# A change to a kernel

A Trainium2 kernel in raw Bass. Each change is traced through the code before it is run; then its result is given, and at the end why.

## The inputs

The reference program's inputs, by name, type and shape:

~~~text
x: float32 [3125, 128]
src: int32 [100000]
dst: int32 [100000]
edge_type_4: int32 [100000]
edge_weight: float32 [100000]
L0_gnn_W1w: float32 [128, 128]
L0_gnn_W1b: float32 [128]
L0_gnn_U1w: float32 [128, 128]
L0_gnn_U1b: float32 [128]
L0_gnn_W2w: float32 [128, 128]
L0_gnn_W2b: float32 [128]
L0_gnn_U2w: float32 [128, 128]
L0_gnn_U2b: float32 [128]
L0_gnn_W3w: float32 [128, 128]
L0_gnn_W3b: float32 [128]
L0_gnn_U3w: float32 [128, 128]
L0_gnn_U3b: float32 [128]
L0_gnn_bn_g: float32 [128]
L0_gnn_bn_b: float32 [128]
L0_gnn_m_w0: float32 [128, 128]
L0_gnn_m_b0: float32 [128]
L0_gnn_m_bng: float32 [128]
L0_gnn_m_bnb: float32 [128]
L0_gnn_m_w1: float32 [128, 128]
L0_gnn_m_b1: float32 [128]
L1_gnn_W: float32 [4, 128, 128]
L1_gnn_attn_src: float32 [4, 4, 32]
L1_gnn_attn_dst: float32 [4, 4, 32]
L1_gnn_bias: float32 [128]
L1_gnn_ln_gamma: float32 [128]
L1_gnn_ln_beta: float32 [128]
L2_gnn_q_w: float32 [128, 128]
L2_gnn_q_b: float32 [128]
L2_gnn_k_w: float32 [128, 128]
L2_gnn_v_w: float32 [128, 128]
L2_gnn_out_w: float32 [128, 128]
L2_gnn_out_b: float32 [128]
L2_gnn_g1: float32 [128]
L2_gnn_b1: float32 [128]
L2_gnn_lin1_w: float32 [512, 128]
L2_gnn_lin1_b: float32 [512]
L2_gnn_lin2_w: float32 [128, 512]
L2_gnn_lin2_b: float32 [128]
L2_gnn_g2: float32 [128]
L2_gnn_b2: float32 [128]
L3_gnn_Wm: float32 [257, 128]
L3_gnn_bm: float32 [128]
L3_gnn_W1: float32 [256, 128]
L3_gnn_b1: float32 [128]
L3_gnn_W2: float32 [128, 128]
L3_gnn_b2: float32 [128]
~~~

## The kernel

This version passes the check below. Parts that the changes do not touch are left out, as marked.

~~~python
from contextlib import ExitStack, contextmanager
import concourse.bass as bass
from concourse import mybir
F32 = mybir.dt.float32
F16 = mybir.dt.float16
BF16 = mybir.dt.bfloat16
I32 = mybir.dt.int32
ALU = mybir.AluOpType
ACT = mybir.ActivationFunctionType
AX = mybir.AxisListType
P = 128
N, D, E = 3125, 128, 100000
# ... lines 13 to 15 left out
HALF = 14
BODY = 2 * HALF
TURNS = 28
T = BODY * TURNS
# ... lines 20 to 22 left out
RING = 4
LOOPS = T // (RING * HALF)
AHEAD = RING * HALF
assert T == LOOPS * RING * HALF
GROUP = 3
SIZES = [3, 2, 3, 2]
PER_HALF = len(SIZES)
GROUPS = 2 * PER_HALF
# ... lines 31 to 35 left out
SLOT = 132
# ... lines 37 to 46 left out
RH = REL * H1
H2, D2 = 8, 16
FF = 4
R1 = REL * D + 2 * RH
R2 = D + 2 * H2
HS = D + H1
# ... lines 53 to 73 left out
    eng.nop(nofuse=True)
# ... lines 75 to 77 left out
    def sem(name):
        sems.append(nc.alloc_semaphore(f"{of}_{name}"))
        return sems[-1]
# ... lines 81 to 83 left out
def lanes(rows):
    return rows[0:EP, :].rearrange("(p t) f -> p t f", p=P)
def allocate(nc, ctx):
    m = Memory()
    def sb(name, shape, dt=F32):
        return ctx.enter_context(nc.sbuf_tensor(name, shape, dt))
# ... lines 90 to 115 left out
    m.rows = sb("rows", [P, len(ROWS), D])
# ... lines 117 to 123 left out
    m.psum = ctx.enter_context(nc.psum_tensor("psum", [P, 8, 512], F32))
# ... lines 125 to 156 left out
def setup_phase(nc, m, I):
    with phase(nc, "setup_phase") as sem:
        A = Arena(m)
# ... lines 160 to 204 left out
        ps = m.psum
        WGROUPS = SLOTS // 4
        (S_DSTF, S_LOI, S_HII, S_LO, S_HI, S_PREV) = range(1, 7)
        with nc.Block() as block:
# ... lines 209 to 248 left out
            def _(eng):
# ... lines 250 to 261 left out
                eng.dma_start(m.rows2[EP:EP + 1, :], neutral[0:1, R1 - RH - D - H2:R1 - RH + H2]).then_inc(zeroed, 16)
                eng.dma_start(m.rows3[EP:EP + 1, :], neutral[0:1, R1:R1 + D]).then_inc(zeroed, 16)
                for rows, width in ((m.rows1, R1), (m.rows2, R2), (m.rows3, D)):
                    eng.dma_start(rows[EP + 1:EP + 1 + P, :], zeros[:, 0:width]).then_inc(zeroed, 16)
# ... lines 266 to 269 left out
            def _(eng):
# ... lines 271 to 276 left out
                with eng.Fori(0, TURNS) as i:
# ... lines 278 to 281 left out
                for r, name in enumerate(ROWS):
                    eng.dma_start(m.rows[:, r, :], I[name].partition_broadcast(P)).then_inc(l_small, 16)
# ... lines 284 to 308 left out
            def _(eng):
# ... lines 310 to 313 left out
                with eng.Fori(0, TURNS) as i:
# ... lines 315 to 345 left out
            def _(eng):
# ... lines 347 to 365 left out
                with eng.Fori(0, TURNS) as i:
# ... lines 367 to 373 left out
                def step(ins):
                    nonlocal n
                    n += 1
                    ins.then_inc(prep, 1)
# ... lines 378 to 432 left out
def layer0_edges(nc, m, I):
    with phase(nc, "layer0_edges") as sem:
        A = Arena(m)
# ... lines 436 to 441 left out
        rows = [A(GROUP, SLOT) for _ in range(GROUPS)]
# ... lines 443 to 452 left out
        ps = m.psum
# ... lines 454 to 457 left out
        carried = sem("x_carried")
# ... lines 459 to 476 left out
        with nc.Block() as block:
            @block.sync
            def _(eng):
# ... lines 480 to 486 left out
                with eng.Fori(0, TURNS - 1) as i:
                    hold(eng, carried, i * BODY + 2)
# ... lines 489 to 492 left out
                    hold(eng, carried, i * BODY + HALF + 2)
# ... lines 494 to 497 left out
                hold(eng, carried, (TURNS - 1) * BODY + 2)
# ... lines 499 to 506 left out
            def _(eng):
# ... lines 508 to 512 left out
                with eng.Fori(0, TURNS) as i:
                    for g in range(GROUPS):
                        eng.wait_ge(kept, i * GROUPS + g + 2)
                        eng.wait_ge(ranked, (i * GROUPS + g + 1) * 2 + 1)
                        for k in range(len(grouped(g))):
# ... lines 518 to 521 left out
                            eng.indirect_dma_start(out=m.tabs[j], out_offset=bass.IndirectOffsetOnAxis(ap=idx[g][:, k:k + 1], axis=0),
                                                   in_=rows[g][:, k, 0:D], in_offset=None, compute_op=ALU.add).then_inc(added[j], 16)
# ... lines 524 to 526 left out
            def _(eng):
# ... lines 528 to 533 left out
                eng.engine_nop().then_inc(carried, 1)
# ... lines 535 to 537 left out
                def name_rows(i, v):
# ... lines 539 to 543 left out
                    eng.scalar_tensor_tensor(out=repeat[:, 0:k], in0=rows[v][:, 0:k, D], scalar=order_floor, in1=of[:, TO_SPARE, cols],
# ... lines 545 to 559 left out
                def group(i, g, started):
# ... lines 561 to 563 left out
                    for s in grouped(g) + [placed(g)]:
                        j = s % HALF
                        prev = xr[h][:, j - 1, :] if j else xr[1 - h][:, HALF - 1, :]
                        eng.wait_ge(carried, i * BODY + s + 1)
                        eng.scalar_tensor_tensor(out=xr[h][:, j, :], in0=prev, scalar=keeps[:, s:s + 1], in1=xr[h][:, j, :],
                                                 op0=ALU.mult, op1=ALU.add).then_inc(carried, 1)
# ... lines 570 to 584 left out
                def turn(i, started):
                    eng.wait_ge(carried, i * BODY + 1)
                    if started:
                        hold(eng, ranked, (i * GROUPS - NAME_LAG) * 2 + 1)
                        hold(eng, hot_made, i * PLACED - HOT_LAG)
                        eng.tensor_copy(old_marks, marks).then_inc(staged, 1)
                    else:
                        eng.engine_nop().then_inc(staged, 1)
                    eng.wait_ge(staged, 5 * i + 1)
                    eng.tensor_copy(keeps, m.keep[:, bass.ds(i * BODY, BODY)]).then_inc(staged, 1)
                    eng.tensor_copy(marks[:, SRC, :], m.src[:, bass.ds(i * BODY, BODY)]).then_inc(staged, 1)
                    eng.wait_ge(staged, 5 * i + 3)
                    eng.tensor_scalar(marks[:, TO_SPARE, :], marks[:, SRC, :], -1.0, m.spare[:, 0:1], ALU.mult, ALU.add).then_inc(staged, 1)
                    eng.tensor_scalar(marks[:, CENTRED, :], marks[:, SRC, :], float(-HALF_N), None, ALU.add).then_inc(staged, 1)
                    eng.wait_ge(staged, 5 * i + 5)
                    for g in range(GROUPS):
                        group(i, g, started)
                turn(0, False)
                with eng.Fori(1, TURNS) as i:
                    turn(i, True)
                last = TURNS - 1
                rest(last, PAIRS - 1)
                for v in range(GROUPS - NAME_LAG, GROUPS):
                    name_rows(last, v)
                lowest(last, PAIRS - 1)
                for n in range(PLACED - HOT_LAG, PLACED):
                    one_hot(last, n)
            @block.tensor
            def _(eng):
# ... lines 614 to 627 left out
                def turn(i, started):
                    for g in range(GROUPS):
                        eng.wait_ge(eq_made, i * GROUPS + g + 2)
                        eng.wait_ge(weighed, i * BODY + grouped(g)[-1] + 2)
                        eng.wait_ge(kept, i * GROUPS + g + 1)
                        for k in range(len(grouped(g))):
                            t = eng.matmul(sums[:, k, 0:D + 1], eq[g % DEEP][:, k, :], xv[g % DEEP][:, k, 0:D + 1], start=True, stop=True)
                        t.then_inc(summed, 1)
                        if started or g >= PLACE_LAG:
                            place(i, g - PLACE_LAG)
                turn(0, False)
                with eng.Fori(1, TURNS) as i:
                    turn(i, True)
# ... lines 641 to 643 left out
            def _(eng):
# ... lines 645 to 647 left out
                def keep_rows(i, v):
# ... lines 649 to 652 left out
                    eng.activation(rows[v][:, 0:k, 0:D + 1], sums[:, 0:k, 0:D + 1], ACT.Copy).then_inc(kept, 1)
# ... lines 654 to 656 left out
                def turn(i, started):
                    eng.wait_ge(weighed, i * BODY + 1)
                    eng.activation(vals, m.val[:, bass.ds(i * BODY, BODY)], ACT.Copy).then_inc(vals_staged, 1)
                    eng.wait_ge(vals_staged, i + 1)
                    for g in range(GROUPS):
                        h, q = g // PER_HALF, g // 2
                        eng.wait_ge(summed, i * GROUPS + g + 1)
                        for k, s in enumerate(grouped(g)):
                            eng.wait_ge(carried, i * BODY + s + 2)
                            eng.activation(xv[g % DEEP][:, k, 0:D], xr[h][:, s % HALF, :], ACT.Copy, scale=vals[:, s:s + 1]).then_inc(weighed, 1)
                        s = placed(g)
                        eng.wait_ge(carried, i * BODY + s + 2)
                        if g % 2 == 0:
                            eng.wait_ge(put, i * PLACED + g + 2)
                        eng.activation(xp[q][:, g % 2, :], xr[h][:, s % HALF, :], ACT.Copy, scale=vals[:, s:s + 1]).then_inc(weighed, 1)
                        if g % 2:
                            eng.wait_ge(weighed, i * BODY + s + 2)
                            eng.activation(high[q], xp[q], ACT.Copy).then_inc(high_made, 1)
                        if started or g:
                            keep_rows(i, g - 1)
                        if g % 2 == 0 and (started or q):
                            middle(i, q - 1)
                turn(0, False)
                with eng.Fori(1, TURNS) as i:
                    turn(i, True)
# ... lines 682 to 684 left out
class Steps:
    def __init__(self, eng, sem, start=0):
        self.eng, self.sem, self.n = eng, sem, start
    def put(self, ins):
        ins.then_inc(self.sem, 1)
# ... lines 690 to 692 left out
    def then(self, ins):
        self.put(ins)
# ... lines 695 to 702 left out
def layer0_nodes(nc, m, I):
    with phase(nc, "layer0_nodes") as sem:
        A = Arena(m)
# ... lines 706 to 713 left out
        sd_b, scale, shift = A(1), A(1), A(1)
# ... lines 715 to 722 left out
        ps = m.psum
# ... lines 724 to 755 left out
        with nc.Block() as block:
# ... lines 757 to 780 left out
            def _(eng):
# ... lines 782 to 823 left out
                def turn(k):
                    eng.wait_ge(x_made, k + 1)
                    if k >= 2:
                        eng.wait_ge(x_k, k - 1)
                    for n, b in enumerate(range(*blocks(k))):
                        t = eng.transpose(ps[:, k % 2, n * P:(n + 1) * P], m.xN[:, b, :], m.ident[:, :])
                    t.then_inc(x_t, 1)
# ... lines 831 to 843 left out
                in_turns((second_map, None, None, turn, tables))
            @block.scalar
            def _(eng):
# ... lines 847 to 864 left out
                for k, (at, n) in enumerate(CHUNKS):
                    eng.activation(hT[:, at:at + n], oT[:, at:at + n], ACT.Relu, bias=shift, scale=scale).then_inc(h_made, 1)
# ... lines 867 to 872 left out
                for k, (at, n) in enumerate(CHUNKS):
                    eng.activation(h2T[:, at:at + n], gT[:, at:at + n], ACT.Relu, bias=shift, scale=scale).then_inc(h2_made, 1)
# ... lines 875 to 890 left out
            def _(eng):
# ... lines 892 to 899 left out
                v.then(eng.tensor_tensor(m.xN[:, :, :], m.xN[:, :, :], spread(m.rows[:, ROWS.index("L0_gnn_m_b1"), :], 1, [P, NB, D]), ALU.add))
# ... lines 901 to 913 left out
                def norm(var, root, scaled, g, b):
# ... lines 915 to 918 left out
                    v.then(eng.tensor_tensor(scale, sd_b, c(g), ALU.mult))
                    v.then(eng.tensor_tensor(sd_b, mv_b[:, 0:1], scale, ALU.mult))
# ... lines 921 to 965 left out
        self.before = before
# ... lines 967 to 969 left out
COLS = HALF + 1
def maxima_step(eng, step, resets, e, fwd, top, gap):
    n = fwd.shape[1] * COLS
    def flat(t):
        return t.rearrange("p a t -> p (a t)")
    if step == 0:
        return eng.tensor_copy(e[:, :, 0:1], fwd[:, :, HALF:COLS])
# ... lines 977 to 980 left out
    return eng.scalar_tensor_tensor(out=gap, in0=top, scalar=FLOOR, in1=e, op0=ALU.max, op1=ALU.subtract)
# ... lines 982 to 987 left out
def layer1_edges(nc, m, I):
    with phase(nc, "layer1_edges") as sem:
        A = Arena(m)
        states = A(2 * HALF * R1)
        rows = [states[:, h * HALF * R1:(h + 1) * HALF * R1].rearrange("p (t f) -> p t f", f=R1) for h in range(2)]
# ... lines 993 to 998 left out
        e, fwd, *top = ([m.xT[:, W + k * RH * COLS:W + (k + 1) * RH * COLS].rearrange("p (a t) -> p a t", t=COLS) for k in range(5)]
                        + [A(RH, COLS)])
        gap = [A(RH, COLS) for _ in range(2)]
        ex = [A(RH, COLS) for _ in range(2)]
        sums = [A(RH, COLS) for _ in range(2)]
# ... lines 1004 to 1007 left out
        all_keeps = [A(RH * COLS) for _ in range(2)]
        resets = [A(RH * COLS + 1) for _ in range(2)]
# ... lines 1010 to 1012 left out
        SUM, MAX = REL * D, REL * D + RH
# ... lines 1014 to 1016 left out
        exped, hot_made, masked, filled = sem("exponentials"), sem("relations_staged"), sem("features_apart"), sem("state_columns_filled")
# ... lines 1018 to 1023 left out
        def half(i, k):
            return (i + k // RING, k % RING)
# ... lines 1026 to 1033 left out
        def inner(t):
            return t[:, :, 1:COLS].rearrange("p a t -> p t a")
        with nc.Block() as block:
            @block.sync
            def _(eng):
                for c in range(2):
                    eng.dma_start(ed_all[:, c * T // 2:(c + 1) * T // 2, :], lanes(m.seg_dst)[:, c * T // 2:(c + 1) * T // 2, :]).then_inc(ed_in[c], 16)
                with eng.Fori(0, LOOPS) as i:
                    for k in range(RING):
                        hold(eng, summed, sums_before(i, k) + SUMS1)
                        hold(eng, filled, 2 * nth(i, k) + 4)
                        eng.dma_start(lanes(m.rows1)[:, edges(i, k), :], rows[k % 2]).then_inc(stored, 16)
# ... lines 1046 to 1048 left out
            def _(eng):
                eng.indirect_dma_start(out=ed_first, out_offset=None, in_=m.dst1,
                                       in_offset=bass.IndirectOffsetOnAxis(ap=m.lane_first[:, 0:1], axis=0)).then_inc(ed_first_in, 16)
                with eng.Fori(0, LOOPS) as i:
# ... lines 1053 to 1060 left out
            def _(eng):
                def over_heads(t):
                    return t[:, 0:RH * COLS].rearrange("p (a t) -> p a t", t=COLS)[:, :, 1:COLS]
# ... lines 1064 to 1068 left out
                def fill(k):
                    eng.activation(rows[k % 2][:, :, SUM:MAX], inner(sums[k % 2]), ACT.Copy).then_inc(filled, 1)
                    eng.activation(rows[k % 2][:, :, MAX:R1], inner(top[k]), ACT.Copy).then_inc(filled, 1)
# ... lines 1072 to 1078 left out
                def exponentials(i, k):
# ... lines 1080 to 1084 left out
                    eng.activation(ex[k % 2], gap[k % 2], ACT.Exp, scale=-1.0).then_inc(exped, 1)
                    stage_resets(*half(i, k + 2))
                def set_apart(i, k, ts):
                    for t in ts:
                        eng.wait_ge(summed, sums_before(i, k) - SUMS1 + OLD1 + t + 1)
                        for r in range(REL - (t < BY_DVE)):
                            eng.activation(apart[:, t, r * D:(r + 1) * D], feat[k][:, t, 0:D], ACT.Copy, scale=hot[k % 2][:, t, r:r + 1]).then_inc(masked, 1)
                def turn(i, last):
                    for k in range(RING):
                        eng.wait_ge(hot_made, nth(i, k) + 1)
                        eng.wait_ge(weighed, weighed_before(i, k) + 2)
                        set_apart(i, k, range(HALF // 2))
                        if k + 1 < RING or not last:
                            exponentials(*half(i, k + 1))
                        set_apart(i, k, range(HALF // 2, HALF))
                        hold(eng, summed, sums_before(i, k))
                        stage_keeps(*half(i, k + 1))
                        eng.wait_ge(rows_free, nth(i, k) + 1)
                        fill((k - 1) % RING)
                exponentials(0, 0)
                with eng.Fori(0, LOOPS - 1) as i:
                    turn(i, False)
                turn(LOOPS - 1, True)
                eng.wait_ge(summed, sums_before(LOOPS, 0))
                fill(RING - 1)
            @block.vector
            def _(eng):
# ... lines 1112 to 1136 left out
                f.then(eng.memset(rows[1][:, HALF - 1, :], 0.0))
                def score(i, k, step):
                    now = e[:, :, 1:COLS]
                    eng.wait_ge(scored, SCORES1 * nth(i, k) + step + 1)
                    if step == 0:
                        eng.wait_ge(landed[k], 16 * HALF * (i + 1))
                        eng.wait_ge(marks, nth(i, k) + 1)
                        ins = eng.tensor_tensor(score4, feat[k][:, :, D:HS], ed[:, edges(i, k), :], ALU.add)
                    elif step == 1:
                        ins = eng.scalar_tensor_tensor(out=score4, in0=score4, scalar=0.2, in1=score4, op0=ALU.mult, op1=ALU.max)
                    elif step == 2:
                        ins = eng.tensor_tensor(now.rearrange("p (r a) t -> p t r a", a=H1), spread(score4, 2, [P, HALF, REL, H1]),
                                                spread(m.other_rel[:, edges(i, k), :], 3, [P, HALF, REL, H1]), ALU.add)
                    else:
                        ins = maxima_step(eng, step - 3, resets[k % 2], e, fwd, top[k], gap[k % 2])
                    ins.then_inc(scored, 1)
                def weigh(i, k, step):
                    if step == 0:
                        eng.wait_ge(exped, nth(i, k) + 1)
                        eng.tensor_reduce(weight, ex[k % 2][:, :, 1:COLS].rearrange("p (r a) t -> p t a r", a=H1), AX.X, ALU.add).then_inc(weighed, 1)
# ... lines 1157 to 1165 left out
                def add_up(i, k, weighs=True, scores=True):
                    v = LoopSteps(eng, summed, sums_before(i, k))
                    h = k % 2
                    row, before = rows[h], rows[1 - h][:, HALF - 1, :]
                    eng.wait_ge(rows_free, nth(i, k) + 2)
                    eng.wait_ge(kept, 2 * nth(i, k) + 2)
                    v.put(eng.tensor_tensor(old.rearrange("p (a d) -> p a d", d=D1), before[:, 0:SUM].rearrange("p (a d) -> p a d", d=D1),
                                            ex[h][:, :, 0:1].broadcast_to([P, RH, D1]), ALU.mult))
                    v.wait()
                    v.then(eng.tensor_tensor(ex[h][:, :, 0], ex[h][:, :, 0], sums[1 - h][:, :, HALF], ALU.mult))
                    v.put(eng.tensor_tensor_scan(sums[h].rearrange("p a t -> p (a t)"), all_keeps[h], ex[h].rearrange("p a t -> p (a t)"), 0.0, ALU.mult, ALU.add))
                    for j in range(HALF):
# ... lines 1178 to 1181 left out
                        v.put(eng.scalar_tensor_tensor(out=row[:, j, 0:SUM], in0=row[:, j - 1, 0:SUM] if j else old, scalar=keeps[h][:, j:j + 1],
                                                       in1=apart[:, j, :], op0=ALU.mult, op1=ALU.add))
                        if scores and j < SCORES1:
                            score(*half(i, k + 2), j)
                        if weighs and j == BY_DVE:
                            weigh(*half(i, k + 1), 2)
                        if scores and j >= HALF - 2:
                            weigh(*half(i, k + 2), j - (HALF - 2))
# ... lines 1190 to 1198 left out
                with eng.Fori(0, LOOPS - 1) as i:
                    for k in range(RING):
                        add_up(i, k)
                for k in range(RING):
                    add_up(LOOPS - 1, k, weighs=k + 1 < RING, scores=k + 2 < RING)
                eng.wait_ge(filled, 2 * nth(LOOPS, 0) + 2)
                f.then(eng.tensor_copy(m.lane_end[:, 0:R1], rows[1][:, HALF - 1, :]))
def carry_sums(nc, m, states, chunks, heads):
    with phase(nc, f"carry_sums_{heads}") as sem:
        A = Arena(m)
        W, C, H, DH = chunks * P, chunks, heads, P // heads
        R = W + 2 * C * H
        wide = [A(3, P) for _ in range(C)]
        run = [A(3, P + 1) for _ in range(C)]
        ex = [A(2, P) for _ in range(C)]
# ... lines 1214 to 1218 left out
        ps = m.psum
# ... lines 1220 to 1222 left out
        exps_of, exped = sem("exponents"), sem("exponentials")
# ... lines 1224 to 1228 left out
        with nc.Block() as block:
# ... lines 1230 to 1250 left out
            def _(eng):
                for c in range(C):
                    eng.wait_ge(exps_of, c + 1)
                    eng.activation(ex[c], ex[c], ACT.Exp).then_inc(exped, 1)
                eng.wait_ge(merge_of, 1)
                eng.activation(dm, dm, ACT.Exp).then_inc(merge_exp, 1)
            @block.vector
            def _(eng):
# ... lines 1259 to 1269 left out
                for c in range(C):
                    eng.wait_ge(turned, c + 1)
                    v.then(eng.tensor_tensor_scan(run[c][:, 2, 1:P + 1], m.whole_neg[:, :], ps[:, c, 2 * P:3 * P], -BIG, ALU.add, ALU.max))
                    v.put(eng.tensor_tensor(ex[c][:, 1, :], ps[:, c, 2 * P:3 * P], run[c][:, 2, 1:P + 1], ALU.subtract))
                    v.then(eng.tensor_tensor(ex[c][:, 0, :], run[c][:, 2, 0:P], m.whole_neg[:, :], ALU.add))
                    v.then(eng.tensor_tensor(ex[c][:, 0, :], ex[c][:, 0, :], run[c][:, 2, 1:P + 1], ALU.subtract))
                    eng.engine_nop().then_inc(exps_of, 1)
                for c in range(C):
                    eng.wait_ge(exped, c + 1)
                    for k in range(2):
                        v.put(eng.tensor_tensor(add[c][:, k, :], ps[:, c, k * P:(k + 1) * P], ex[c][:, 1, :], ALU.mult))
                    v.wait()
                    for k in range(2):
                        v.put(eng.tensor_tensor_scan(run[c][:, k, 1:P + 1], ex[c][:, 0, :], add[c][:, k, :], 0.0, ALU.mult, ALU.add))
# ... lines 1284 to 1310 left out
def layer1_nodes(nc, m, I):
    with phase(nc, "layer1_nodes") as sem:
        A = Arena(m)
        SUM, MAX = REL * D, REL * D + RH
# ... lines 1315 to 1322 left out
        kv = [A(4, 2 * D) for _ in range(2)]
        ps = m.psum
        def r(name):
            return m.rows[:, ROWS.index(name), :]
# ... lines 1327 to 1334 left out
        expo, exped = sem("exponents"), sem("exponentials")
# ... lines 1336 to 1341 left out
        with nc.Block() as block:
# ... lines 1343 to 1354 left out
            def _(eng):
                for k in range(NCH):
                    b0, b1 = blocks(k)
                    eng.wait_ge(kv_made, 2 * k + 2)
                    eng.dma_start(m.table2.rearrange("(b p) f -> p b f", p=P)[:, b0:b1, :], kv[k % 2][:, 0:b1 - b0, :]).then_inc(stored[k % 2], 16)
# ... lines 1360 to 1365 left out
            def _(eng):
                def turn(k):
                    eng.wait_ge(x_made, k + 1)
                    if k >= 2:
                        eng.wait_ge(x_k, k - 1)
                    for n, b in enumerate(range(*blocks(k))):
                        t = eng.transpose(ps[:, k % 2, n * P:(n + 1) * P], m.xN[:, b, :], m.ident[:, :])
                    t.then_inc(x_t, 1)
# ... lines 1374 to 1385 left out
                in_turns((turn, maps))
            @block.scalar
            def _(eng):
                def exponentials(k):
                    b0, b1 = blocks(k)
                    eng.wait_ge(expo, k + 1)
                    eng.activation(fac[:, b0:b1, :], fac[:, b0:b1, :], ACT.Exp).then_inc(exped, 1)
# ... lines 1393 to 1400 left out
                def keys_values(k):
# ... lines 1402 to 1404 left out
                    for h in range(2):
                        n = min(max(blocks(k)[1] - blocks(k)[0] - 2 * h, 0), 2)
                        if n:
                            eng.activation(kv[k % 2][:, 2 * h:2 * h + n, :].rearrange("p b f -> p (b f)"),
# ... lines 1409 to 1412 left out
            @block.vector
            def _(eng):
                v = Steps(eng, vec)
                scale = float(D2) ** -0.5
                v.put(eng.tensor_tensor(kept_in, m.xN[:, :, :], spread(r("L1_gnn_bias"), 1, [P, NB, D]), ALU.add))
                v.put(eng.tensor_tensor(shifted, m.xN[:, :, :], spread(r("L1_gnn_ln_beta"), 1, [P, NB, D]), ALU.add))
                v.put(eng.tensor_scalar(q_bias, r("L2_gnn_q_b"), scale, None, ALU.mult))
                def exponents(k):
                    b0, b1 = blocks(k)
                    eng.wait_ge(state_in[k], 16 * (b1 - b0))
                    eng.tensor_scalar(fac[:, b0:b1, :], st[:, b0:b1, MAX:R1], 0.0, None, ALU.min).then_inc(expo, 1)
                def moments(n, k):
                    for b in range(*blocks(k)):
                        v.put(eng.bn_stats(st_n[:, b, :], y[:, b, :]))
                    v.wait()
                    for b in range(*blocks(k)):
                        v.put(eng.bn_aggr(mv_n[:, b, :], st_n[:, b, :]))
                    v.wait()
                    eng.engine_nop().then_inc(varn[n], 1)
                def relations(k):
                    b0, b1 = blocks(k)
                    f, d, yk = fac[:, b0:b1, :], den[:, b0:b1, :], y[:, b0:b1, :]
                    eng.wait_ge(exped, k + 1)
                    v.then(eng.tensor_tensor(d, st[:, b0:b1, SUM:MAX], f, ALU.mult))
                    v.then(eng.tensor_scalar(d, d, 1e-8, None, ALU.add))
                    v.then(eng.reciprocal(d, d))
                    v.then(eng.tensor_tensor(f, f, d, ALU.mult))
                    acc = st[:, b0:b1, 0:SUM].rearrange("p b (a d) -> p b a d", d=D1)
                    v.then(eng.tensor_tensor(acc, acc, spread(f, 3, [P, b1 - b0, RH, D1]), ALU.mult))
                    v.then(eng.tensor_tensor(yk, st[:, b0:b1, 0:D], kept_in[:, b0:b1, :], ALU.add))
                    for j in range(1, REL):
                        v.then(eng.tensor_tensor(yk, yk, st[:, b0:b1, j * D:(j + 1) * D], ALU.add))
                    moments(0, k)
                def norm(k):
                    b0, b1 = blocks(k)
                    eng.wait_ge(rootn[0], k + 1)
                    for b in range(b0, b1):
                        v.put(eng.scalar_tensor_tensor(out=y[:, b, :], in0=y[:, b, :], scalar=mv_n[:, b, 0:1], in1=r("L1_gnn_ln_gamma"),
                                                       op0=ALU.subtract, op1=ALU.mult))
                    v.then(eng.reciprocal(sd_n[:, b0:b1], sd_n[:, b0:b1]))
                    for b in range(b0, b1):
                        v.put(eng.scalar_tensor_tensor(out=y[:, b, :], in0=y[:, b, :], scalar=sd_n[:, b:b + 1], in1=shifted[:, b, :],
                                                       op0=ALU.mult, op1=ALU.add))
                    v.wait()
                    moments(1, k)
                def norm_behind(k):
                    b0, b1 = blocks(k)
                    eng.wait_ge(rootn[1], k + 1)
                    v.then(eng.reciprocal(sd_n[:, b0:b1], sd_n[:, b0:b1]))
                    for b in range(b0, b1):
                        v.put(eng.tensor_scalar(m.xN[:, b, :], y[:, b, :], mv_n[:, b, 0:1], sd_n[:, b:b + 1], ALU.subtract, ALU.mult))
                    v.wait()
                    eng.engine_nop().then_inc(x_made, 1)
                def queries(k):
                    b0, b1 = blocks(k)
                    eng.wait_ge(qkv_sum, k + 1)
                    eng.scalar_tensor_tensor(out=q2[:, b0:b1, :], in0=ps[:, 2 + k % 2, 0:CHUNKS[k][1]].rearrange("p (b f) -> p b f", f=D), scalar=scale,
                                             in1=spread(q_bias, 1, [P, b1 - b0, D]), op0=ALU.mult, op1=ALU.add).then_inc(q_made, 1)
                in_turns((exponents, relations, norm, norm_behind, queries))
SCORES2 = 2 + 4
OLD2 = 3
SUMS2 = OLD2 + HALF
def layer2_edges(nc, m, I):
    with phase(nc, "layer2_edges") as sem:
        A = Arena(m)
        kv = [A(HALF, 2 * D) for _ in range(RING)]
        q = [A(HALF, D) for _ in range(RING)]
        rows = [A(HALF, R2) for _ in range(2)]
        prod = A(HALF, D)
# ... lines 1482 to 1488 stand in the diff
        resets = [A(H2 * COLS + 1) for _ in range(2)]
        idx = [A(HALF, dt=I32) for _ in range(RING)]
# ... lines 1491 to 1497 stand in the diff
        staged = [sem(f"indices_staged{k}") for k in range(RING)]
        landed = [sem(f"keys_values_landed{k}") for k in range(RING)]
        free = [sem(f"keys_values_used{k}") for k in range(RING)]
        stored, rows_free = sem("states_stored"), sem("states_free")
        def carried_before(i, k):
            return i * (RING * HALF) + k * HALF + 1
        def scores_before(i, k):
# ... lines 1505 to 1510 stand in the diff
            @block.sync
            def _(eng):
                def load(i, k):
                    eng.dma_start(q[k % RING], lanes(m.seg_rows)[:, edges(i, k), :]).then_inc(q_in[k % RING], 16)
                def turn(i, last):
                    for k in range(RING):
                        hold(eng, carried, carried_before(i, k) + 1)
                        if k == 0 or not last:
                            load(i, k + RING - 1)
                        hold(eng, summed, sums_before(i, k) + SUMS2)
                        eng.dma_start(lanes(m.rows2)[:, edges(i, k), :], rows[k % 2]).then_inc(stored, 16)
                        hold(eng, stored, 16 * RING * i + 16 * k + 16)
                        eng.nop().then_inc(rows_free, 1)
                for k in range(RING - 1):
                    load(0, k)
                with eng.Fori(0, LOOPS - 1) as i:
                    turn(i, False)
                turn(LOOPS - 1, True)
            @block.gpsimd
            def _(eng):
                eng.indirect_dma_start(out=q[RING - 1][:, HALF - 1, :], out_offset=None, in_=m.query2,
                                       in_offset=bass.IndirectOffsetOnAxis(ap=m.lane_first[:, 0:1], axis=0)).then_inc(q_first, 16)
                with eng.Fori(0, LOOPS) as i:
                    for k in range(RING):
                        hold(eng, staged[k], i + 1)
                        hold(eng, free[k], i + 1)
                        for j in range(HALF):
                            eng.indirect_dma_start(out=kv[k][:, j, :], out_offset=None, in_=m.table2,
                                                   in_offset=bass.IndirectOffsetOnAxis(ap=idx[k][:, j:j + 1], axis=0)).then_inc(landed[k], 16)
            @block.scalar
            def _(eng):
                def stage_marks(k, at):
                    eng.activation(resets[k % 2][:, 0:H2 * COLS].rearrange("p (a t) -> p a t", t=COLS)[:, :, 1:COLS],
                                   spread(m.reset[:, at], 1, [P, H2, HALF]), ACT.Copy).then_inc(marks, 1)
# ... lines 1545 to 1554 stand in the diff
                        eng.activation(idx[k], m.src[:, edges(i, RING + k)], ACT.Copy).then_inc(staged[k], 1)
# ... lines 1556 to 1567 stand in the diff
                for h in range(2):
                    f.put(eng.memset(resets[h], -BIG))
                f.put(eng.memset(fwd, -BIG))
                f.put(eng.memset(rows[1][:, HALF - 1, 0:MAX], 0.0))
                f.put(eng.memset(rows[1][:, HALF - 1, MAX:R2], -BIG))
                f.wait()
                for k in range(RING):
                    eng.engine_nop().then_inc(free[k], 1)
                eng.engine_nop().then_inc(rows_free, 2)
                eng.engine_nop().then_inc(carried, 1)
# ... lines 1578 to 1585 stand in the diff
                        eng.wait_ge(marks, 2 * RING * i + 2 * k + 2)
                    eng.wait_ge(carried, carried_before(i, k) + j)
                    eng.scalar_tensor_tensor(out=q[k][:, j, :], in0=q[k][:, j - 1, :] if j else q[k - 1][:, HALF - 1, :],
                                             scalar=carry_keeps[k % 2][:, j:j + 1], in1=q[k][:, j, :], op0=ALU.mult, op1=ALU.add).then_inc(carried, 1)
                def score(i, k, step):
# ... lines 1591 to 1598 stand in the diff
                        ins = maxima_step(eng, step - 2, resets[k % 2], e, fwd, top[k % 2], gap[k % 2])
                    ins.then_inc(scored, 1)
                def add_up(i, k, scores=True, carries=True):
                    v = LoopSteps(eng, summed, sums_before(i, k))
                    h = k % 2
                    row, before = rows[h], rows[1 - h][:, HALF - 1, :]
                    eng.wait_ge(exped, i * RING + k + 1)
                    eng.wait_ge(rows_free, i * RING + k + 1)
                    v.put(eng.tensor_tensor(row[:, :, 0:D].rearrange("p t (a d) -> p t a d", d=D2),
                                            kv[k][:, :, D:2 * D].rearrange("p t (a d) -> p t a d", d=D2),
                                            spread(ex[h][:, :, 1:COLS].rearrange("p a t -> p t a"), 3, [P, HALF, H2, D2]), ALU.mult))
                    v.put(eng.tensor_tensor(old[:, 0:SUM].rearrange("p (a d) -> p a d", d=D2), before[:, 0:SUM].rearrange("p (a d) -> p a d", d=D2),
                                            ex[h][:, :, 0:1].broadcast_to([P, H2, D2]), ALU.mult))
                    v.then(eng.tensor_tensor(old[:, SUM:MAX], before[:, SUM:MAX], ex[h][:, :, 0], ALU.mult))
                    eng.nop(nofuse=True).then_inc(free[k], 1)
                    eng.wait_ge(kept, i * RING + k + 1)
                    eng.wait_ge(filled, 2 * RING * i + 2 * k + 2)
                    for j in range(HALF):
                        v.wait()
                        v.put(eng.scalar_tensor_tensor(out=row[:, j, 0:MAX], in0=row[:, j - 1, 0:MAX] if j else old, scalar=keeps[h][:, j:j + 1],
                                                       in1=row[:, j, 0:MAX], op0=ALU.mult, op1=ALU.add))
                        if carries:
                            carry(*half(i, k + 2), j)
                        if scores and 2 <= j < 2 + SCORES2:
                            score(*half(i, k + 1), j - 2)
                    v.wait()
                    assert v.n == SUMS2
                for k in range(2):
                    for j in range(HALF):
                        carry(0, k, j)
                for step in range(SCORES2):
                    score(0, 0, step)
                with eng.Fori(0, LOOPS - 1) as i:
                    for k in range(RING):
                        add_up(i, k)
                for k in range(RING):
                    add_up(LOOPS - 1, k, scores=k + 1 < RING, carries=k + 2 < RING)
                f.then(eng.tensor_copy(m.lane_end[:, 0:R2], rows[1][:, HALF - 1, :]))
def layer2_nodes(nc, m, I):
    with phase(nc, "layer2_nodes") as sem:
        A = Arena(m)
        st = A(NB, R2)
        big = A(4 * NP)
        q, y = (big[:, j * NP:(j + 1) * NP].rearrange("p (b f) -> p b f", f=D) for j in range(2))
        aT, sT = (big[:, j * NP:(j + 1) * NP] for j in range(2, 4))
        kvn = A(NB, 2 * D)
        hid = [kvn[:, 8 * k:8 * k + 8, :].rearrange("p b f -> p (b f)").rearrange("p (j n) -> p j n", j=FF) for k in range(2)]
        out = kvn[:, 16:20, :].rearrange("p b f -> p (b f)").rearrange("p (a b f) -> p a b f", a=2, f=D)
        own = A(NB, H2)
        top = A(NB, H2)
        ex = A(2, NB * H2)
        den = A(NB, H2)
        st_b = A(len(REALCH), 6)
        mv_b = A(2)
        sd_b, scale, shift = A(1), A(1), A(1)
        st_n = A(NB, 6)
        mv_n = A(NB, 2)
        sd_n = A(NB)
        ps = m.psum
        SUM, MAX = D, D + H2
        aN = st[:, :, 0:D]
        bT = aT
        def c(name):
            k = COLUMNS.index(name)
            return m.cols[:, k:k + 1]
        NCH = len(CHUNKS)
        state_in = [sem(f"states_landed{k}") for k in range(NCH)]
        own_in = [sem(f"own_rows_landed{k}") for k in range(NCH)]
        vec = sem("vector_steps")
        expo, exped = sem("exponents"), sem("exponentials")
# ... lines 1669 to 1678 left out
        with nc.Block() as block:
# ... lines 1680 to 1697 left out
            def _(eng):
# ... lines 1699 to 1739 left out
                def turn(k):
                    eng.wait_ge(x_made, k + 1)
                    if k >= 2:
                        eng.wait_ge(x_k, k - 1)
                    for n, b in enumerate(range(*blocks(k))):
                        t = eng.transpose(ps[:, k % 2, n * P:(n + 1) * P], m.xN[:, b, :], m.ident[:, :])
                    t.then_inc(x_t, 1)
# ... lines 1747 to 1754 left out
                in_turns((back, None, None, turn, table))
            @block.scalar
            def _(eng):
                def exponentials(k):
                    b0, b1 = blocks(k)
                    eng.wait_ge(expo, k + 1)
                    eng.activation(ex[:, :, b0 * H2:b1 * H2], ex[:, :, b0 * H2:b1 * H2], ACT.Exp).then_inc(exped, 1)
# ... lines 1762 to 1769 left out
                for k, (at, n) in enumerate(CHUNKS):
                    eng.activation(bT[:, at:at + n], sT[:, at:at + n], ACT.Identity, bias=shift, scale=scale).then_inc(b_made, 1)
# ... lines 1772 to 1780 left out
                for k, (at, n) in enumerate(CHUNKS):
                    eng.activation(sT[:, at:at + n], sT[:, at:at + n], ACT.Identity, bias=shift, scale=scale).then_inc(b2_made, 1)
# ... lines 1783 to 1798 left out
            def _(eng):
                v = Steps(eng, vec)
                ex4 = ex.rearrange("p k (b a) -> p k b a", a=H2)
# ... lines 1802 to 1807 left out
                def exponents(k):
# ... lines 1809 to 1811 left out
                    v.then(eng.tensor_tensor(t, own[:, b0:b1, :], st[:, b0:b1, MAX:R2], ALU.max))
                    v.put(eng.tensor_tensor(ex4[:, 0, b0:b1, :], st[:, b0:b1, MAX:R2], t, ALU.subtract))
                    v.then(eng.tensor_tensor(ex4[:, 1, b0:b1, :], own[:, b0:b1, :], t, ALU.subtract))
                    eng.engine_nop().then_inc(expo, 1)
                def values(k):
                    b0, b1 = blocks(k)
                    d, a, own_values = den[:, b0:b1, :], aN[:, b0:b1, :], kvn[:, b0:b1, D:2 * D]
                    eng.wait_ge(exped, k + 1)
                    v.then(eng.tensor_tensor(d, st[:, b0:b1, SUM:MAX], ex4[:, 0, b0:b1, :], ALU.mult))
# ... lines 1821 to 1826 left out
                    for j, x in ((0, a), (1, own_values)):
                        x4 = x.rearrange("p b (a d) -> p b a d", d=D2)
                        v.put(eng.tensor_tensor(x4, x4, spread(ex4[:, j, b0:b1, :], 3, [P, b1 - b0, H2, D2]), ALU.mult))
# ... lines 1830 to 1842 left out
                def norm(var, root, scaled, gamma, beta):
# ... lines 1844 to 1847 left out
                    v.then(eng.tensor_tensor(scale, sd_b, c(gamma), ALU.mult))
                    v.then(eng.tensor_tensor(sd_b, mv_b[:, 0:1], scale, ALU.mult))
# ... lines 1850 to 1888 left out
def layer3_edges(nc, m, I):
    with phase(nc, "layer3_edges") as sem:
        A = Arena(m)
# ... lines 1892 to 1894 left out
        rows = [A(HALF, D) for _ in range(2)]
# ... lines 1896 to 1904 left out
        ps = m.psum
# ... lines 1906 to 1916 left out
        summed, found_summed, carried, scanned = sem("messages_summed"), sem("found_messages_summed"), sem("maxima_carried"), sem("halves_scanned")
# ... lines 1918 to 1922 left out
        with nc.Block() as block:
            @block.sync
            def _(eng):
# ... lines 1926 to 1929 left out
                def store(i, h):
                    hold(eng, turned_back[h], i + 1)
                    eng.dma_start(lanes(m.rows3)[:, bass.ds(i * BODY + h * HALF, HALF), :], rows[h]).then_inc(stored[h], 16)
# ... lines 1933 to 1936 left out
                with eng.Fori(1, TURNS - 1) as i:
# ... lines 1938 to 1947 left out
            def _(eng):
# ... lines 1949 to 1957 left out
                with eng.Fori(1, TURNS) as i:
# ... lines 1959 to 1963 left out
            def _(eng):
# ... lines 1965 to 1976 left out
                def scale(i, h, n):
# ... lines 1978 to 1983 left out
                    for j in range(n):
                        s = h * HALF + j
                        t = eng.activation(scaled_w[:, j, :], m.edge_w[:, :], ACT.Copy, scale=act_vals[:, s:s + 1])
# ... lines 1987 to 1991 left out
                def turn_back(i, h):
                    eng.wait_ge(scanned, 2 * i + h + 2)
                    eng.wait_ge(stored[h], 16 * i + 16)
                    eng.activation(rows[h], maxima[h][:, :, 1:HALF + 1].rearrange("p f t -> p t f"), ACT.Copy).then_inc(turned_back[h], 1)
# ... lines 1996 to 1998 left out
                scale(0, 0, HALF)
                split()
                next_indices(0, 0, HALF)
                scale(0, 1, HALF)
# ... lines 2003 to 2005 left out
                with eng.Fori(1, TURNS) as i:
                    scale(i, 0, HALF)
# ... lines 2008 to 2013 left out
                    scale(i, 1, HALF - FOUND)
# ... lines 2015 to 2019 left out
            def _(eng):
# ... lines 2021 to 2023 left out
                with eng.Fori(1, TURNS) as i:
# ... lines 2025 to 2035 left out
            def _(eng):
# ... lines 2037 to 2055 left out
                def half(i, h, n, before, hots):
                    eng.wait_ge(scanned, 2 * i + h + 1)
                    eng.tensor_copy(msg[:, :, 0], maxima[1 - h][:, :, HALF]).then_inc(carried, 1)
                    eng.wait_ge(landed[h], 16 * before)
                    eng.wait_ge(scaled, 2 * i + h + 1)
                    by_edge = msg.rearrange("p f t -> p t f")
                    eng.tensor_tensor(by_edge[:, 1:n + 1, :], feat[h][:, 0:n, :], scaled_w[:, 0:n, :], ALU.add).then_inc(summed, 1)
                    if n < HALF:
                        eng.wait_ge(turned, i + 1)
                        eng.wait_ge(vals_staged, i + 1)
                        for j in range(n, HALF):
                            s = h * HALF + j
                            eng.scalar_tensor_tensor(out=by_edge[:, j + 1, :], in0=m.edge_w[:, :], scalar=act_vals[:, s:s + 1],
                                                     in1=rows_found[:, j - n, :], op0=ALU.mult, op1=ALU.add).then_inc(found_summed, 1)
                    for hot_of in hots[:1]:
                        one_hot(*hot_of)
                    eng.wait_ge(spread_out[h], i + 1)
                    eng.wait_ge(carried, 2 * i + h + 1)
                    eng.wait_ge(summed, 2 * i + h + 2)
                    if n < HALF:
                        eng.wait_ge(found_summed, i * FOUND + 1)
                    eng.wait_ge(turned_back[h], i)
                    eng.tensor_tensor_scan(maxima[h].rearrange("p f t -> p (f t)"), resets[h].rearrange("p f t -> p (f t)"),
                                           msg.rearrange("p f t -> p (f t)"), -BIG, ALU.add, ALU.max).then_inc(scanned, 1)
                    for hot_of in hots[1:]:
                        one_hot(*hot_of)
                EARLY = HALF - 1
                eng.wait_ge(ids_made, 1)
                half(0, 0, HALF, HALF, [(1, b) for b in range(EARLY)])
                split()
                half(0, 1, HALF, HALF, [(1, b) for b in range(EARLY, NB)])
                with eng.Fori(1, TURNS - 1) as i:
                    half(i, 0, HALF, i * HALF + HALF, [(i + 1, b) for b in range(EARLY)])
                    half(i, 1, HALF - FOUND, i * (HALF - FOUND) + HALF, [(i + 1, b) for b in range(EARLY, NB)])
                last = TURNS - 1
                half(last, 0, HALF, last * HALF + HALF, [])
                half(last, 1, HALF - FOUND, last * (HALF - FOUND) + HALF, [])
                eng.wait_ge(scanned, 2 * TURNS + 1)
                f.then(eng.tensor_copy(m.lane_end[:, 0:D], maxima[1][:, :, HALF]))
def layer3_nodes(nc, m, I, result):
    with phase(nc, "layer3_nodes") as sem:
        A = Arena(m)
# ... lines 2098 to 2106 left out
        ps = m.psum
        def r(name):
            return m.rows[:, ROWS.index(name), :]
# ... lines 2110 to 2117 left out
        with nc.Block() as block:
# ... lines 2119 to 2141 left out
            def _(eng):
                def turn(k):
                    eng.wait_ge(a_made, k + 1)
                    if k >= 2:
                        eng.wait_ge(a_k, k - 1)
                    for n, b in enumerate(range(*blocks(k))):
                        t = eng.transpose(ps[:, k % 2, n * P:(n + 1) * P], agg[:, b, :], m.ident[:, :])
                    t.then_inc(a_t, 1)
# ... lines 2150 to 2172 left out
                in_turns((turn, hidden, outputs))
            @block.scalar
            def _(eng):
# ... lines 2176 to 2184 left out
                def root(k):
                    first, last = blocks(k)
                    eng.wait_ge(varn, k + 1)
                    eng.activation(sd_n[:, first:last], mv_n[:, first:last, 1], ACT.Sqrt, bias=m.eps[:, 0:1]).then_inc(rootn, 1)
# ... lines 2189 to 2233 left out
def gnn_resnorm_stack(nc, I, out):
    with ExitStack() as ctx:
# ... lines 2236 to 2243 left out
        carry_sums(nc, m, m.rows2, 1, H2)
# ... lines 2245 to 2261 left out
    arrays, I, outs = {}, {}, []
# ... lines 2263 to 2265 left out
        I[name] = nc.dram_tensor(f"in_{name}_dram", a.shape, _mybir.dt.from_np(a.dtype), kind="ExternalInput").ap()
# ... lines 2267 to 2273 left out
~~~

## The check

Each version is built for the chip and then run in the instruction-level simulator with its race detector on. The run must end, and the outputs must be finite and agree with the reference within bounds. A version can fail by a data race, a semaphore race, a deadlock, NaN or inf, wrong values, a read of memory that it has not written, or a refusal by the build. The simulator fills memory that was never written with NaN and refuses most reads of bytes that still belong to an earlier tile. The race detector takes semaphore waits and drains, with what follows from them, as order. Queue order serves between TensorE's matmuls and transposes, except in the row-tile case below; on another engine it does not order a compute instruction's write after an earlier compute instruction's read, whatever the distance. It also counts as data races, when nothing orders them, two engines on one PSUM bank and 32-partition quadrant, reads included; two matmuls from different row tiles of one tiling mode into one bank and quadrant; and two Pool instructions in which different Q7 cores both read or both write the same 16 partitions, the cores being counted from each operand's start partition. A wait on an engine's compute instruction covers its earlier compute instructions. Most reads of SBUF or PSUM bytes last written under another tensor's name are refused, padding included.

## Change 1, to the kernel above

~~~diff
--- before.py
+++ after.py
@@ -1482,7 +1482,8 @@
         e, fwd = A(H2, COLS), A(H2, COLS)
         top = [A(H2, COLS) for _ in range(2)]
         gap = [A(H2, COLS) for _ in range(2)]
-        ex = [A(H2, COLS) for _ in range(2)]
+        ex = [m.psum[:, h, 0:H2 * COLS].rearrange("p (a t) -> p a t", t=COLS) for h in range(2)]
+        query = m.psum[:, 4:8, :].rearrange("p a (t f) -> p (a t) f", f=D)[:, 0:HALF, :]
         old = A(D + H2)
         carry_keeps = [A(HALF) for _ in range(2)]
         keeps = [A(HALF) for _ in range(2)]
@@ -1491,7 +1492,7 @@
         SUM, MAX = D, D + H2
         q_first, q_in = sem("first_queries_landed"), [sem(f"queries_landed{k}") for k in range(RING)]
         begun = sem("buffers_begun")
-        carried = sem("queries_carried")
+        carried, in_psum = sem("queries_carried"), sem("queries_in_psum")
         scored, summed = sem("score_steps"), sem("sum_steps")
         exped, filled = sem("exponentials"), sem("state_columns_filled")
         marks, kept = sem("resets_staged"), sem("keeps_staged")
@@ -1505,6 +1506,8 @@
             return i * (RING * SCORES2) + k * SCORES2 + 1
         def sums_before(i, k):
             return i * (RING * SUMS2) + (k + 1) * SUMS2
+        def half(i, k):
+            return (i + k // RING, k % RING)
         def edges(i, k):
             return bass.ds(i * (RING * HALF) + k * HALF, HALF)
         with nc.Block() as block:
@@ -1545,10 +1548,14 @@
                     eng.activation(carry_keeps[k % 2], m.keep[:, at], ACT.Copy).then_inc(marks, 1)
                 for k in range(RING):
                     eng.activation(idx[k], m.src[:, k * HALF:(k + 1) * HALF], ACT.Copy).then_inc(staged[k], 1)
+                def keep_query(i, k):
+                    eng.wait_ge(carried, carried_before(i, k) + HALF)
+                    eng.activation(query, q[k], ACT.Copy).then_inc(in_psum, 1)
                 eng.wait_ge(begun, 5)
                 for k in range(2):
                     stage_marks(k, edges(0, k))
-                with eng.Fori(0, LOOPS) as i:
+                keep_query(0, 0)
+                def turn(i, last):
                     for k in range(RING):
                         h = k % 2
                         hold(eng, landed[k], 16 * HALF * (i + 1))
@@ -1556,12 +1563,16 @@
                         hold(eng, scored, scores_before(i, k) + SCORES2)
                         eng.activation(ex[h], gap[h], ACT.Exp, scale=-1.0).then_inc(exped, 1)
                         stage_marks(k, edges(i, k + 2))
+                        if k + 1 < RING or not last:
+                            keep_query(*half(i, k + 1))
                         hold(eng, summed, sums_before(i, k) - SUMS2 + OLD2)
                         eng.activation(keeps[h], m.keep[:, edges(i, k)], ACT.Copy).then_inc(kept, 1)
                         eng.wait_ge(rows_free, i * RING + k + 1)
-                        eng.wait_ge(exped, i * RING + k + 1)
-                        eng.activation(rows[h][:, :, SUM:MAX], ex[h][:, :, 1:COLS].rearrange("p a t -> p t a"), ACT.Copy).then_inc(filled, 1)
+                        eng.activation(rows[h][:, :, SUM:MAX], gap[h][:, :, 1:COLS].rearrange("p a t -> p t a"), ACT.Exp, scale=-1.0).then_inc(filled, 1)
                         eng.activation(rows[h][:, :, MAX:R2], top[h][:, :, 1:COLS].rearrange("p a t -> p t a"), ACT.Copy).then_inc(filled, 1)
+                with eng.Fori(0, LOOPS - 1) as i:
+                    turn(i, False)
+                turn(LOOPS - 1, True)
             @block.vector
             def _(eng):
                 f = Steps(eng, begun)
@@ -1578,8 +1589,6 @@
                 eng.engine_nop().then_inc(scored, 1)
                 eng.engine_nop().then_inc(summed, SUMS2)
                 eng.wait_ge(q_first, 16)
-                def half(i, k):
-                    return (i + k // RING, k % RING)
                 def carry(i, k, j):
                     if j == 0:
                         eng.wait_ge(q_in[k], 16 * i + 16)
@@ -1591,8 +1600,8 @@
                     eng.wait_ge(scored, scores_before(i, k) + step)
                     if step == 0:
                         eng.wait_ge(landed[k], 16 * HALF * (i + 1))
-                        eng.wait_ge(carried, carried_before(i, k) + HALF)
-                        ins = eng.tensor_tensor(prod, q[k], kv[k][:, :, 0:D], ALU.mult)
+                        eng.wait_ge(in_psum, i * RING + k + 1)
+                        ins = eng.tensor_tensor(prod, query, kv[k][:, :, 0:D], ALU.mult)
                     elif step == 1:
                         ins = eng.tensor_reduce(e[:, :, 1:COLS].rearrange("p a t -> p t a"), prod.rearrange("p t (a d) -> p t a d", d=D2), AX.X, ALU.add)
                     else:
~~~

### Trace

1. Diff, in order.
 - `ex` moves from two SBUF tiles to PSUM banks 0 and 1, 8*15 = 120 fp32 (480 bytes) each. `query` is new, over banks 4 to 7.
 - The new semaphore is `in_psum`.
 - `half` moves ahead of the Block.
 - ScalarE gains `keep_query`, a prologue call, and a `turn(i, last)` with its last trip peeled.
 - The SUM:MAX fill now comes from `gap` through Exp, and its `exped` wait is gone.
 - VectorE's own `half` is dropped.
 - Score step 0 waits on `in_psum` instead of `carried`, and reads `query` instead of `q[k]`.

2. Shapes. `m.psum` is [P, 8, 512]. `[:, 4:8, :]` split by f=128 gives strides a 512 and t 128 with 4 t per a, so `(a t)` merges into 16 rows of 128. `[:, 0:HALF, :]` keeps 14 rows, 1792 fp32, which ends inside bank 7. `q[k]` is [P, 14, 128] and `kv[k][:, :, 0:D]` has the same shape. The shapes agree.

3. Operand rules. ScalarE writes fp32 to PSUM, which is a 4-byte dtype. The Trainium skill's PSUM page lets a VectorE instruction take at most one PSUM tensor input. `prod` takes query (PSUM) and kv (SBUF). The row product takes kv and ex. The two `old` products take `before` (SBUF) and ex. Each has one PSUM input and an SBUF output. Can one activation span four banks? The one-bank rule is for matmul outputs, the ScalarE page allows 4K of free dim in PSUM, and 1792 is within that. A little doubt stays.

4. Does score read `query` too early? `carried` starts at 1 and `carried_before(0,0)` = 1. `keep_query(0, 0)` waits for 1+14 = 15, which is all 14 carries of q[0], then raises `in_psum` to 1. `score(0,0,0)` waits for 1. `keep_query(0,1)` makes it 2, and `score(0,1,0)` in `add_up(0,0)` waits for 2. Middle: in trip 5, k=3, `half(5,4)` = (6,0) waits for 25. Before it stand 24 copies (positions 0 to 23), and the copy for (6,0) is the 25th. End: `turn(13, True)` skips k=3 and VectorE's `scores=k + 1 < RING` skips the same one, so 56 copies meet 56 scores.

5. Is the single `query` overwritten while VectorE reads it? `keep_query(k+1)` follows `hold(eng, scored, scores_before(i, k) + SCORES2)` in the same turn. That value means all six steps of score k are complete, the read in step 0 included. This orders the bytes and also the bank access in banks 4 to 7.

6. Banks 0 and 1. The Exp of turn k writes bank k%2. The last readers of that bank are the first three sums of `add_up(k-2)`. Score k runs in `add_up(k-1)`, so its completed `scored` count covers those older VectorE instructions. The read in the other direction waits for `exped` at i*RING+k+1. While Exp k writes bank h, VectorE may be reading ex[1-h], which is another bank. `query` shares no bank with either. No TensorE block shows in the printed part of this phase. Column 0, used by `old`, is written because Exp covers all of `gap[h]`.

7. Is the `exped` wait still needed before the SUM:MAX fill? The activation no longer reads `ex`. It reads `gap[h]`, finished under the `scored` hold, and computes the same exp(-gap). Does VectorE rewrite `gap[h]` under this later read? The next writer is score k+2, inside `add_up(k+1)`, after `eng.wait_ge(filled, 2 * RING * i + 2 * k + 2)` for k+1. That count includes both fills of k. At k=0 the wait is 2. At k=1 it is 4, before score 2 touches gap[0]. The `top` buffers have the same cover.

8. Fill against the older state row. `rows[h]` is read as `before` in `add_up(k-1)`. The fill of k stays behind the hold at `sums_before - SUMS2 + OLD2`. For k=1, `sums_before(0,1)` = 34, so the hold is 34-17+3 = 20, which is three sums into `add_up(0,0)` (start 17). The seeded row rows[1] has been read by then.

9. ScalarE is a new reader of `q`. Sync at turn k loads slot (k+3)%4, that of q[k-1]. Its `carried` hold alone passes early, once carry(k,0) is done. But the preceding sync turn held `summed` at the end of `add_up(k-1)`. VectorE reached that only after score(k-1), whose step 0 waited for the copy of q[k-1]. So ScalarE's read is ordered before the DMA. The carry of q[k+1] only reads q[k], so it does not disturb the copy.

10. Deadlock, first trip. ScalarE stages marks 2 and 4 before `keep_query(0,0)`. VectorE's carries of k=0 and 1 need marks 2 and 4, and precede `score(0,0)`. ScalarE resumes at carried 15, VectorE scores, and turn 0 runs Exp and stages marks to 6. `keep_query(0,1)` needs carried 29, which VectorE reached before `score(0,0)`. Then `kept` and `filled` release `add_up(0,0)`. Its carries of k=2 need marks 6, already raised. In general, copy k+1 needs carries made in `add_up(k-1)`, while turn k's `kept` serves `add_up(k)`: no cycle.

11. Peeled last trip. Turn 13 reads `m.keep` up to 728+5*14+14 = 812 columns and `m.src` up to 728+7*14+14 = 840 = T + AHEAD. The loop reached the same columns before with a register. The widths stand in omitted lines. The bytes accessed are unchanged, so only a static bound check could differ, and 840 is exactly T+AHEAD.

12. Semaphores and names. `in_psum` is raised only by ScalarE and waited for only by VectorE, with a growing threshold. `half` is defined before both users. Both PSUM views belong to one tensor, `psum`, and are written in this phase before their reads. SBUF use shrinks by 960 bytes per partition.

13. Forecast. No fault was found. The riskiest new access is the single-buffered ScalarE write of `query`, closed by the `scored` hold earlier in the same turn. The remaining doubt is the four-bank write and the omitted table widths. The version should pass.

Verdict before the run: it passes the check (chance of passing: 90 in 100).

### Result

The version passed the check. It also gave the right result on a Trainium2 chip.

## Why change 1 passed

A near version failed with a data race:

~~~text
PsumBankConflict: PSUM bank conflict (core 0): Activation READ(psum) and the earlier DVE READ(psum) both use PSUM bank 0, partitions 0-31, and nothing orders them: the earlier instruction is DVE instruction #4437 and engine Activation is only synchronized with DVE instructions through #4434.
Prior Instruction I-7699 : DVE TensorTensor out=[dt.float32@arena_set+28176:[[35040, 128], [1, 8]]] in=[dt.float32@arena_set+25520:[[35040, 128], [1, 8]], dt.float32@psum_set:[[4096, 128], [15, 8]]] op=AluOpType.mult  update:S[layer2_edges_sum_steps]++1
[cut]
~~~

From that version to this one:

~~~diff
--- before.py
+++ after.py
@@ -1569,6 +1569,5 @@
                         eng.activation(keeps[h], m.keep[:, edges(i, k)], ACT.Copy).then_inc(kept, 1)
                         eng.wait_ge(rows_free, i * RING + k + 1)
-                        eng.wait_ge(exped, i * RING + k + 1)
-                        eng.activation(rows[h][:, :, SUM:MAX], ex[h][:, :, 1:COLS].rearrange("p a t -> p t a"), ACT.Copy).then_inc(filled, 1)
+                        eng.activation(rows[h][:, :, SUM:MAX], gap[h][:, :, 1:COLS].rearrange("p a t -> p t a"), ACT.Exp, scale=-1.0).then_inc(filled, 1)
                         eng.activation(rows[h][:, :, MAX:R2], top[h][:, :, 1:COLS].rearrange("p a t -> p t a"), ACT.Copy).then_inc(filled, 1)
                 with eng.Fori(0, LOOPS - 1) as i:
~~~

The riskiest place is bank h (0 or 1), which `ex[h]` now occupies. Once Exp of half k has raised `exped`, the first three sums of `add_up(k)` on VectorE read `ex[h]`. ScalarE goes on to the SUM:MAX fill at the same time. Its `hold(eng, summed, sums_before(i, k) - SUMS2 + OLD2)` covers only the first three sums of `add_up(k-1)`: the value is 20 for k=1, and `add_up(0,1)` starts at 34. So nothing orders the fill after VectorE's reads of half k.

What keeps it right is that the fill takes its input from `gap[h]`, in SBUF, with `ACT.Exp, scale=-1.0`. ScalarE never reads banks 0 and 1 here. It only writes them in Exp, behind the `scored` hold, which follows the sums of `add_up(k-2)`.

The near version filled from `ex[h]`. Its message names an Activation READ and a DVE READ of bank 0. The printed TensorTensor, with the `[15, 8]` operand in `psum_set`, fits `before[:, SUM:MAX]` times `ex[h][:, :, 0]`. The dropped `exped` wait ordered ScalarE after its own Exp only.

The deciding rule is in the check and the message: reads count too. The Trainium skill's PSUM page measures the same collision on trn2. The near version on a chip: not run.

The trace in hindsight. The forecast was right. One sentence of step 6 is false, without harm: while Exp k writes bank h, VectorE cannot be reading `ex[1-h]`, since those reads are the first three sums of `add_up(k-1)`, which come before score k and so lie behind the `scored` hold (for k=0 there are none), and the sums of `add_up(k)` wait for `exped`. Step 7 decided it, noting that the fill "no longer reads `ex`", with step 6 ordering the Exp write against VectorE's reads of the bank. Neither says that two reads of one bank would themselves conflict, which is the hazard the near version met; step 8's hold at 20 shows why the hold could not have helped. The recounts agree: 15 and 29 for `carried`, 25 in the middle trip, 56 copies, 812 and 840 columns, 960 bytes saved.

The result settles two doubts: the ScalarE write of `query` across banks 4 to 7 (step 3) was accepted and gave the right result on the chip, and the peeled last trip (step 11), which rested on left-out table widths, stayed in bounds.

To carry over. When a buffer with readers on two engines moves from SBUF to PSUM, check each pair of readers as well as each write, because two unordered reads of one bank and quadrant conflict; a reader that takes its data from SBUF instead leaves that pair.
